# A change to a kernel

A Trainium2 kernel in raw Bass. Each change is traced through the code before it is run; then its result is given, and at the end why.

## The inputs

The reference program's inputs, by name, type and shape:

~~~text
x: float32 [4, 1024, 512]
ctx_1024: float32 [4, 64, 512]
fside_Bx16xSxS2_0: float32 [4, 16, 1024, 64]
L0_xattn_wq: float32 [512, 1024]
L0_xattn_bq: float32 [1024]
L0_xattn_wk: float32 [512, 1024]
L0_xattn_bk: float32 [1024]
L0_xattn_wv: float32 [512, 1024]
L0_xattn_bv: float32 [1024]
L0_xattn_wo: float32 [1024, 512]
L0_xattn_bo: float32 [512]
L0_xattn_ln_g: float32 [512]
L0_xattn_ln_b: float32 [512]
L1_xattn_ln1_g: float32 [512]
L1_xattn_ln1_b: float32 [512]
L1_xattn_ln2_g: float32 [512]
L1_xattn_ln2_b: float32 [512]
L1_xattn_ln3_g: float32 [512]
L1_xattn_ln3_b: float32 [512]
L1_xattn_a1_wq: float32 [512, 512]
L1_xattn_a1_wk: float32 [512, 512]
L1_xattn_a1_wv: float32 [512, 512]
L1_xattn_a1_wo: float32 [512, 512]
L1_xattn_a1_bo: float32 [512]
L1_xattn_a2_wq: float32 [512, 512]
L1_xattn_a2_wk: float32 [512, 512]
L1_xattn_a2_wv: float32 [512, 512]
L1_xattn_a2_wo: float32 [512, 512]
L1_xattn_a2_bo: float32 [512]
L1_xattn_ff_w1: float32 [512, 4096]
L1_xattn_ff_b1: float32 [4096]
L1_xattn_ff_w2: float32 [2048, 512]
L1_xattn_ff_b2: float32 [512]
L1_xattn_d_q1: float32 [1]
L1_xattn_d_k1: float32 [1]
L1_xattn_d_v1: float32 [1]
L1_xattn_d_w1: float32 [1]
L1_xattn_d_q2: float32 [1]
L1_xattn_d_k2: float32 [1]
L1_xattn_d_v2: float32 [1]
L1_xattn_d_w2: float32 [1]
~~~

## The kernel

This version passes the check below. Parts that the changes do not touch are left out, as marked.

~~~python
from contextlib import ExitStack
import concourse.bass as bass
from concourse import mybir
F32 = mybir.dt.float32
F32R = mybir.dt.float32r
BF16 = mybir.dt.bfloat16
FP16 = mybir.dt.float16
ALU = mybir.AluOpType
ACT = mybir.ActivationFunctionType
AX = mybir.AxisListType.X
P = 128
B, S, D = 4, 1024, 512
SC = 64
# ... lines 14 to 16 left out
NC = S // CH
NT = CH // P
# ... lines 19 to 32 left out
F_ORDER = ("g0", "a0", "g1", "d0", "a1", "g2", "d1", "a2", "g3", "d2", "a3", "d3")
F_STEPS = [(g[0], int(g[1]), i) for g in F_ORDER for i in range(4)]
F_AT = {step: k for k, step in enumerate(F_STEPS)}
NF = len(F_STEPS)
PIECES = 2 * len(F_ORDER)
F_RING = 3
PIECE_END = [4 * (v // 2) + (3 if F_ORDER[v // 2][0] == "d" else 2 * (v % 2) + 1) for v in range(PIECES)]
LAG_T = 5
# ... lines 41 to 44 left out
class Plan:
    def __init__(self, ends, late=range(0)):
        self.ends = ends
        self.late = late
def host_quarters(in_A, in_S, m_slots):
# ... lines 50 to 56 left out
    for s in range(M_SLOTS):
        ends.append(first + 4 * in_S + 4 * sum(1 for m in m_slots if m <= s))
    assert ends[-1] == 4 * NF
    return Plan(ends, range(start, start + S_SLOTS))
FROM_S = host_quarters(0, 28, [s for s in range(M_SLOTS) if s not in (16, 21)])
FROM_A = host_quarters(8, 18, (0, 1, 2, 3, 4, 6, 10, 11, 12, 13, 15, 16, 18, 20))
ALONE = Plan([4 * (k + 1) for k in range(NF)])
def begins_in_A(n):
    return n % NC == NC - 1 and n < CHUNKS - 1
def host_plan(n):
    return FROM_A if begins_in_A(n) else FROM_S
def steps_ending(plan, i):
# ... lines 69 to 81 stand in the diff
        for v in range(PIECES):
            if begins_in_A(n):
# ... lines 84 to 90 stand in the diff
def block_order():
    order, slot = [], {}
    for b in range(B):
        first = [(NC * b + c, name) for c in range(NC) for name in ("M0", "N0", "M1", "N1", "q1", "k1", "v1")]
        later = [(NC * b + c, name) for c in range(NC) for name in ("o1", "q2", "o2")]
        for i, key in enumerate(first):
            slot[key] = (1, 0, 2)[i % 3]
        for key in later:
            slot[key] = 1 if key[1] == "q2" else 0
        order += first + later
    nth, count = {}, [0] * 3
    for key in order:
        count[slot[key]] += 1
        nth[key] = count[slot[key]]
    return order, slot, nth
# ... lines 106 to 112 stand in the diff
        return B * int(name[1]) + n // NC
    if name[0] == "N":
        return 8 + B * int(name[1]) + n // NC
    return KEPT[name]
def occupant_before(key):
    same = [k for k in BLOCKS[:BLOCKS.index(key)] if SLOT[k] == SLOT[key]]
    return same[-1] if same else None
def bank_fills():
# ... lines 121 to 127 left out
    for b in range(B):
# ... lines 129 to 137 left out
        for n in range(NC * b, NC * b + NC):
# ... lines 139 to 141 left out
            fills += [("o1", n, t, t % 2) for t in range(NT)]
            fills += [("h2T", n, k, 2 + k) for k in range(KT)]
            fills += [("q2", n, m, m) for m in range(HG)]
            for t in range(NT):
                fills += [("s2", n, t, (4, 2)[t % 2]), ("p2T", n, t, 0), ("a2", n, t, 1)]
            fills += [("o2", n, t, (4, 5, 2, 3)[t]) for t in range(NT)]
# ... lines 148 to 150 left out
    place, count = {}, [0] * 8
    for *key, bank in fills:
        place[tuple(key)] = (bank, count[bank])
        count[bank] += 1
# ... lines 155 to 158 left out
SPLITS = ["k0a", "k0b", "v0a", "v0b", "o0a", "o0b", "k2", "v2", "q1", "k1", "v1"]
RAWS = ["k0a", "k0b", "q0a", "q0b", "v0a", "v0b", "o0a", "o0b", "k2", "v2", "q1", "k1", "v1"]
# ... lines 161 to 165 left out
    def __init__(self, sem, keys, by=1):
        self.sem = sem
        self.value = {key: by * (n + 1) for n, key in enumerate(keys)}
    def at(self, key):
        return self.value[key]
def build(nc, a, out):
    ctx = ExitStack()
    with ctx:
        def sb(name, shape, dt=F32):
            return ctx.enter_context(nc.sbuf_tensor(name, shape, dt))
        def sem(name):
            return ctx.enter_context(nc.semaphore(name))
        def signal(name, keys, by=1):
            return Signal(sem(name), keys, by)
        def scope(items):
            with ExitStack() as s:
                return [s.enter_context(nc.sbuf_tensor(n, sh, dt)) for n, sh, dt in items]
        def dram(name, shape, dt=F32):
            return nc.dram_tensor(name, shape, dt, kind="Internal").ap()
        kept = dram("kept", (22, 2, P, 2048))
        pieces = dram("pieces", (PIECES, 2, P, 1024))
# ... lines 187 to 189 left out
        rows = {n: sb(f"row_{n}", [P, a[n].shape[0]]) for n in
                ("L0_xattn_bo", "L0_xattn_ln_g", "L0_xattn_ln_b", "L1_xattn_a1_bo", "L1_xattn_a2_bo", "L1_xattn_ff_b2")}
        cols = {n: sb(f"col_{n}", [P, a[n].shape[0] // P]) for n in
# ... lines 193 to 220 left out
        (raw0, raw1, ps_hi0, ps_hi1, ps_lo0, ps_lo1, ctx_sb, ctxT_hi, ctxT_lo, k0_hi, k0_lo, v0_hi, v0_lo, bq_hi, bq_lo,
         wq_hi, wq_lo, st_hi0, st_hi1, st_lo0, st_lo1, crow_all, k2q, v2q, pq0, pq1) = scope(
# ... lines 223 to 225 left out
            + [(f"{n}0_{part}", [P, PAIRS, B * SC], F32R) for n in "kv" for part in ("hi", "lo")]
            + [(f"bq_{part}", [P, PAIRS, P], F32R) for part in ("hi", "lo")]
            + [(f"wq_{part}", [P, PAIRS, D], F32R) for part in ("hi", "lo")]
# ... lines 229 to 235 left out
        fourth = scope([("fw_hi3", [P, 1024], F32R), ("fw_lo3", [P, 1024], F32R)])
# ... lines 237 to 241 left out
        h3_hi = sb("h3_hi", [P, KT, CH], F32R)
        h3_lo = sb("h3_lo", [P, KT, CH], F32R)
        w0_hi = sb("w0_hi", [P, 4, 512], F32R)
        w0_lo = sb("w0_lo", [P, 4, 512], F32R)
        (prep_raw, prep_hi, prep_lo) = scope([("prep_raw", [P, 4, 512], F32), ("prep_hi", [P, 4, 512], F32R),
                                              ("prep_lo", [P, 4, 512], F32R)])
        u_hi = sb("u_hi", [P, 4, CH], F32R)
        u_lo = sb("u_lo", [P, 4, CH], F32R)
# ... lines 250 to 255 stand in the diff
        fw_hi.append(fourth[0])
        fw_lo.append(fourth[1])
        (_, w1_hi, w1_lo) = scope([("pad_w1", [P, 28 * 256], F32), ("w1_hi", [P, 4, 512], F32R), ("w1_lo", [P, 4, 512], F32R)])
        (z,) = scope([("z", [P, NT, D], F32)])
        bufs = scope([(f"e0_{i}", [P, 8, SC], F32) for i in range(4)]
                     + [("p0_hi0", [P, CH], F32R), ("p0_hi1", [P, CH], F32R), ("p0_lo0", [P, CH], F32R), ("p0_lo1", [P, CH], F32R)]
                     + [(f"fbias{i}", [P, 8, SC], F32) for i in range(3)] + [("crow", [P, H * SC], F32)])
        e0, p0_hi, p0_lo, fbias, crow = bufs[0:4], bufs[4:6], bufs[6:8], bufs[8:11], bufs[11]
        (_, qt0, qt1) = scope([("pad_qt", [P, NT, D], F32), ("qt0", [P, CH], F32), ("qt1", [P, CH], F32)])
        qt = [qt0, qt1]
        NE, NH = 5, 3
        bufs = scope([(f"e1_{i}", [P, S], F32) for i in range(NE)] + [(f"w1b_{i}", [P, S], FP16) for i in range(NH)]
                     + [(f"w1T_{i}", [P, KEYT, P], BF16) for i in range(8)] + [("q1_turned", [P, HG, CH], BF16)])
        e1, w1b, w1T, q1_turned = bufs[:NE], bufs[NE:NE + NH], bufs[NE + NH:-1], bufs[-1]
        bufs = scope([(f"e2_{i}", [P, H, SC], F32) for i in range(NT)] + [("q2T", [P, HG, CH], BF16)]
# ... lines 271 to 286 left out
        shifted = signal("shifted", [("k0", q) for q in range(4)] + [("v0", q) for q in range(4)])
        ctxT_hi_done = signal("ctxT_hi_done", range(2))
        wq_hi_done = signal("wq_hi_done", range(PAIRS))
        st_hi_done = signal("st_hi_done", [g + (i,) for g in GROUPS for i in range(4)])
        group_stored = [sem(f"group_stored{i}") for i in range(2)]
        small_stored = signal("small_stored", ["crow", "k2s", "v2s"], 16)
        kv2_rounded = signal("kv2_rounded", [("k2", 0), ("k2", 1), ("v2", 0), ("v2", 1)])
        prep_loaded = signal("prep_loaded", PREP, 16)
# ... lines 295 to 300 stand in the diff
        f_loaded = [sem(f"f_loaded{i}") for i in range(F_RING + 1)]
        fbias_loaded = [sem(f"fbias_loaded{i}") for i in range(3)]
        batch_loaded = signal("batch_loaded", range(B), 7 * 16)
        q1_turned_loaded = signal("q1_turned_loaded", range(CHUNKS), 32)
        p0_used = signal("p0_used", [(n, i) for n in chunks for i in range(NT)])
        w1T_used = signal("w1T_used", [(n, g) for n in chunks for g in range(UNITS // 4) if g % 4 < 3])
        xhi_done = signal("xhi_done", [(n, k) for n in chunks for k in range(KT)])
        fbias_ready = signal("fbias_ready", [(n, i) for n in chunks for i in range(STEPS0)])
# ... lines 309 to 314 left out
        norms = [(j, n, t) for ns in batches for part in ((0, 1), (2, 3)) for n in ns
                 for js in ((part,) if part[0] == 0 else ((2,), (3,))) for t in range(NT) for j in js]
        var_ready = signal("var_ready", norms)
        rstd_ready = signal("rstd_ready", norms)
        z_keys = [(j, n, t) for ns in batches for part in ((1,), (2, 3)) for n in ns for j in part for t in range(NT)]
        z_ready = signal("z_ready", z_keys)
        bias_added = signal("bias_added", [key for ns in batches for part in (("bo",), ("a1_bo", "a2_bo", "ff_b2"))
                                           for n in ns for key in [(row, n) for row in part]])
# ... lines 323 to 326 left out
        rounded = signal("rounded", [key for ns in batches for keys in (
            [[(kind, n, m) for kind in ("q1", "k1", "v1") for m in range(4)] for n in ns],
            [[("q2", n, m) for m in range(4)] for n in ns]) for ks in keys for key in ks])
# ... lines 330 to 347 left out
        def wait_filled(eng, key):
            i, n = FILL[key]
            eng.wait_ge(filled[i], n + 1)
        def wait_emptied(eng, key):
            i, n = FILL[key]
            eng.wait_ge(emptied[i], n + 1)
        def wait_block(eng, key):
            eng.wait_ge(w_loaded[SLOT[key]], 32 * NTH[key])
        def wait_block_used(eng, key):
            n, name = key
            if name == "N0":
                eng.wait_ge(p0_used.sem, p0_used.at((n, NT - 1)))
            else:
# ... lines 361 to 372 stand in the diff
            return first_in_S(n) + S_SLOTS
        def xs(n, t):
            return x[:, n % 3 * NT + t, :]
        def by_batch(bank_ap):
            return bank_ap.rearrange("p (m b s) -> p b m s", m=2, b=B)
        def of_head(rows_ap, q, h):
            return rows_ap.rearrange("p b (m h s) -> p b m h s", h=2, s=SC)[:, :, 2 * q:2 * q + 2, h, :]
        block = ctx.enter_context(nc.Block())
        SOURCE = {"k0a": ("L0_xattn_wk", 0, 0), "k0b": ("L0_xattn_wk", 0, 512), "v0a": ("L0_xattn_wv", 0, 0),
                  "v0b": ("L0_xattn_wv", 0, 512), "q0a": ("L0_xattn_wq", 0, 0), "q0b": ("L0_xattn_wq", 0, 512),
                  "o0a": ("L0_xattn_wo", 0, 0), "o0b": ("L0_xattn_wo", 512, 0), "q1": ("L1_xattn_a1_wq", 0, 0),
                  "k1": ("L1_xattn_a1_wk", 0, 0), "v1": ("L1_xattn_a1_wv", 0, 0), "o1": ("L1_xattn_a1_wo", 0, 0),
                  "q2": ("L1_xattn_a2_wq", 0, 0), "k2": ("L1_xattn_a2_wk", 0, 0), "v2": ("L1_xattn_a2_wv", 0, 0),
                  "o2": ("L1_xattn_a2_wo", 0, 0)}
        for j in range(4):
            SOURCE[f"a{j}"] = ("L1_xattn_ff_w1", 0, 512 * j)
            SOURCE[f"g{j}"] = ("L1_xattn_ff_w1", 0, FF + 512 * j)
            SOURCE[f"d{j}"] = ("L1_xattn_ff_w2", 512 * j, 0)
        def source(name):
            w, row, col = SOURCE[name]
            return a[w][row:row + 512, col:col + 512].rearrange("(k p) n -> p k n", p=P)
        def flat(t):
            return t[:].bitcast(F32).rearrange("p k n -> p (k n)")
        @block.sync
        def _(sp):
            def load_raw(name):
                r = RAWS.index(name)
                if r >= 2:
                    last = RAWS[r - 2]
                    if last in SPLITS:
                        sp.wait_ge(split_done.sem, split_done.at(last))
                    else:
                        wait_filled(sp, ("wqT", 3 if last == "q0a" else 7))
                sp.dma_start(raw[r % 2][:], source(name)).then_inc(raw_loaded[r % 2].sem, 16)
            def keep_split(name):
                i = SPLITS.index(name) % 2
                sp.wait_ge(split_done.sem, split_done.at(name))
                sp.dma_start(kept[KEPT[name], 0], flat(ps_hi[i])).then_inc(split_kept.sem, 16)
                sp.dma_start(kept[KEPT[name], 1], flat(ps_lo[i])).then_inc(split_kept.sem, 16)
            def store_rows_M(half, j):
                g = GROUPS.index(("M", half, j))
                wait_emptied(sp, ("M", half, j, 1, 1))
                for part, st in enumerate((st_hi, st_lo)):
                    sp.dma_start(kept[B * half:B * half + B, part, :, 512 * j:512 * j + 512].rearrange("b p n -> p b n"),
                                 st[g % 2][:].bitcast(F32)).then_inc(group_stored[g % 2], 16)
            def store_rows_N(m):
                g = GROUPS.index(("N", m))
                wait_emptied(sp, ("N", m, 1, 1))
                r = 8 + B * (m // 4)
                for part, st in enumerate((st_hi, st_lo)):
                    for h in range(2):
                        for odd in range(2):
                            dst = kept[r:r + B, part, 64 * h:64 * h + 64, 512 * (m % 4):512 * (m % 4) + 512]
                            sp.dma_start(dst.rearrange("(g o) p n -> o p g n", o=2)[odd],
# ... lines 427 to 460 left out
            def load_block(key):
                n, name = key
                last = occupant_before(key)
                if last is not None:
                    wait_block_used(sp, last)
                if name == "q2":
                    wait_filled(sp, ("a1", n, HG - 1))
                if SLOT[key] == 2 and n >= NC:
                    wait_filled(sp, ("f", NC * (n // NC) - 2, NF - 1))
                if name in PREP:
                    wait_prep_kept(sp, name)
                s = SLOT[key]
                sp.dma_start(flat(w_hi[s]), kept[kept_row(key), 0]).then_inc(w_loaded[s], 16)
                sp.dma_start(flat(w_lo[s]), kept[kept_row(key), 1]).then_inc(w_loaded[s], 16)
            def load_piece(n, v):
                r = PIECE_SLOT[n, v]
# ... lines 477 to 488 stand in the diff
                        if PIECE_END[v] == k and after is not None:
                            if not (begins_in_A(after[0]) and after[1] in (0, 8, 9)):
                                load_piece(*after)
            def load_x(n):
                i = n % 3
                if n >= 3:
                    sp.wait_ge(out_stored[i].sem, out_stored[i].at(n - 3))
                b, c = divmod(n, NC)
# ... lines 497 to 511 left out
            def load_batch(b):
# ... lines 513 to 517 left out
                                 ).then_inc(batch_loaded.sem, 16)
                for h in range(2):
                    src = v2s[b * SC:b * SC + SC, :].rearrange("s (m h d) -> h s m d", h=2, d=DH)[h]
                    sp.dma_start(v2[64 * h:64 * h + 64, :, DH * h:DH * h + DH], src).then_inc(batch_loaded.sem, 16)
            def load_prep(name):
                p = PREP.index(name)
                if p > 0:
                    sp.wait_ge(prep_lo_done.sem, prep_lo_done.at(PREP[p - 1]))
                sp.dma_start(prep_raw[:], source(name)).then_inc(prep_loaded.sem, 16)
# ... lines 527 to 540 stand in the diff
                    load_batch(b)
                    load_x(n)
                for i in range(3):
                    load_fbias(n, i)
                if n == 0:
                    load_block((0, "M0"))
                    load_block((0, "N0"))
                    load_block((0, "M1"))
# ... lines 549 to 571 stand in the diff
                if c == 0:
                    load_block((n + 1, "M0"))
                    load_block((n + 1, "N0"))
                    load_block((n + 1, "M1"))
                elif n > NC:
# ... lines 577 to 584 stand in the diff
                    turn_queries(n - 1)
            def turn_queries(n):
                for h in range(2):
                    sp.dma_start(q1_turned[64 * h:64 * h + 64, :, :], q1[n % NC][64 - 64 * h:128 - 64 * h, :, :]
                                 ).then_inc(q1_turned_loaded.sem, 16)
# ... lines 590 to 599 stand in the diff
            def middle(n):
                last_of_batch = n % NC == NC - 1
                if n == 0:
                    for v in range(F_RING):
                        load_piece(0, v)
                for s in range(M_SLOTS):
                    if n >= 1:
# ... lines 607 to 612 stand in the diff
                        wait_block_used(sp, (n, "q2"))
                        turn_queries(n + 1)
                    if s == 10 and last_of_batch and n + 1 < CHUNKS:
                        load_block((n + 1, "M0"))
                    if s == 18 and n + 1 < CHUNKS:
                        if last_of_batch:
                            load_block((n + 1, "N0"))
                if n >= 1:
                    store_out(n - 1)
# ... lines 622 to 641 left out
        def _(pool):
# ... lines 643 to 647 left out
            for i, name in enumerate(SPLITS):
                pool.wait_ge(split_hi_done.sem, split_hi_done.at(name))
                r = RAWS.index(name) % 2
                pool.tensor_tensor(ps_lo[i % 2][:], raw[r][:], ps_hi[i % 2][:].bitcast(F32), ALU.subtract
                                   ).then_inc(split_done.sem, 1)
            def prep_low(name):
                pool.wait_ge(prep_hi_done.sem, prep_hi_done.at(name))
                pool.tensor_tensor(prep_lo[:], prep_raw[:], prep_hi[:].bitcast(F32), ALU.subtract
                                   ).then_inc(prep_lo_done.sem, 1)
# ... lines 657 to 659 left out
            def add_bias(n, bias):
                xc = x[:, n % 3 * NT:n % 3 * NT + NT, :]
                row = rows[bias][:].rearrange("p (o d) -> p o d", o=1).broadcast_to((P, NT, D))
                pool.tensor_tensor(xc, xc, row, ALU.add).then_inc(bias_added.sem, 1)
            def cross(n):
# ... lines 665 to 671 left out
                for i in range(STEPS0 + 2):
                    if i < STEPS0:
                        number = n * STEPS0 + i
                        half = i // NT
                        pool.wait_ge(fbias_loaded[number % 3], 16 * (number // 3 + 1))
                        f = fbias[number % 3][:].rearrange("p h s -> p (h s)")
                        pool.tensor_tensor(f, f, crow[:, 512 * half:512 * half + 512], ALU.add).then_inc(fbias_ready.sem, 1)
                    m = i - 2
                    if m >= 0:
                        pool.wait_ge(sum0_ready.sem, sum0_ready.at((n, m)))
                        pool.sem_inc(waits_over, 1)
# ... lines 683 to 690 stand in the diff
                    rsqrt(0, n, t)
                    rsqrt(1, n, t)
                    host(A_TAIL + t)
# ... lines 694 to 701 stand in the diff
                    wait_filled(pool, ("p1T", n, u - NH))
# ... lines 703 to 709 stand in the diff
                        pool.wait_ge(u_hi_done.sem, u_hi_done.at((n, j, m)))
                        pool.tensor_tensor(u_lo[:, m, :], gate[:, m, :], u_hi[:, m, :].bitcast(F32), ALU.subtract
                                           ).then_inc(u_lo_done.sem, 1)
            def self_attention(n):
                for s in range(S_SLOTS):
                    u = s - 2
# ... lines 716 to 723 stand in the diff
                        feed(n - 1, host_plan(n - 1), first_in_S(n) + s)
            def middle(n):
                def host(s):
                    if n >= 1:
# ... lines 728 to 733 stand in the diff
                        pool.wait_ge(z_ready.sem, z_ready.at((2, n, NT - 1)))
                        add_bias(n, "L1_xattn_a2_bo")
                for s in range(2 * NT):
                    host(2 * NT + 2 + s)
                    t = s - 1
                    if 0 <= t < NT:
                        pool.wait_ge(sum2_ready.sem, sum2_ready.at((n, t)))
                        pool.sem_inc(waits_over, 1)
# ... lines 742 to 766 left out
        def _(act):
# ... lines 768 to 779 left out
            def split_high(name):
                i, r = SPLITS.index(name), RAWS.index(name)
                act.wait_ge(raw_loaded[r % 2].sem, raw_loaded[r % 2].at(name))
                if i >= 2:
                    last = SPLITS[i - 2]
                    if last in SPLIT_END:
                        wait_filled(act, SPLIT_END[last])
                    else:
                        act.wait_ge(split_kept.sem, split_kept.at(last))
                act.activation(ps_hi[i % 2][:], raw[r % 2][:], ACT.Copy).then_inc(split_hi_done.sem, 1)
            def shift_pairs(kind, q, hi, bias, factor):
                key = (kind, q)
                wait_filled(act, key)
                for m in (2 * q, 2 * q + 1):
                    part = bank(bank_of(key))[:, 256 * (m % 2):256 * (m % 2) + 256]
                    act.activation(hi[:, m, :], part, ACT.Identity, bias=bias[:, m:m + 1], scale=factor)
                    ins = act.activation(part, part, ACT.Identity, bias=bias[:, m:m + 1], scale=factor)
                ins.then_inc(shifted.sem, 1)
            def high_rows_M(half, j):
                g = GROUPS.index(("M", half, j))
                if g >= 2:
                    wait_group_stored(act, g - 2)
                for i in range(4):
                    key = ("M", half, j, i // 2, i % 2)
                    wait_filled(act, key)
                    act.activation(of_head(st_hi[g % 2][:], i // 2, i % 2), by_batch(bank(bank_of(key))), ACT.Copy
                                   ).then_inc(st_hi_done.sem, 1)
            def high_rows_N(m):
                g = GROUPS.index(("N", m))
                wait_group_stored(act, g - 2)
                for pair in range(2):
                    for h in range(2):
                        key = ("N", m, pair, h)
                        wait_filled(act, key)
                        act.activation(st_hi[g % 2][:, 2 * h + pair, :], bank(bank_of(key)), ACT.Copy).then_inc(st_hi_done.sem, 1)
# ... lines 815 to 822 left out
            for i in range(2):
                wait_filled(act, ("ctxT", i))
                act.activation(ctxT_hi[:, 2 * i:2 * i + 2, :], bank(bank_of(("ctxT", i))).rearrange("p (k t) -> p k t", k=2),
                               ACT.Copy).then_inc(ctxT_hi_done.sem, 1)
# ... lines 827 to 829 left out
            for m in range(PAIRS):
                wait_filled(act, ("wqT", m))
                act.activation(wq_hi[:, m, :], bank(bank_of(("wqT", m))), ACT.Copy).then_inc(wq_hi_done.sem, 1)
            split_high("v0a")
            split_high("v0b")
            for i in range(8):
                key = ("crow", i // 2, i % 2)
                wait_filled(act, key)
                act.activation(of_head(crow_all[:], i // 2, i % 2), by_batch(bank(bank_of(key))), ACT.Copy, scale=0.5
# ... lines 839 to 860 left out
            def prep_high(name):
                p = PREP.index(name)
                act.wait_ge(prep_loaded.sem, prep_loaded.at(name))
                if p > 0:
                    wait_prep_kept(act, PREP[p - 1])
                act.activation(prep_hi[:], prep_raw[:], ACT.Copy).then_inc(prep_hi_done.sem, 1)
            def affine(key, hi, view=lambda v: v, **kw):
                i = bank_of(key)
                wait_filled(act, key)
                act.activation(hi, view(bank(i)), ACT.Identity, **kw)
                act.activation(bank(i), bank(i), ACT.Identity, **kw).then_inc(hi_done.sem, 1)
            def norm_T(kind, n, g, bias, hi):
                for k in range(KT):
                    affine((kind, n, k), hi[:, k, :], scale=cols[g][:, k:k + 1], bias=cols[bias][:, k:k + 1])
            def quantise(key, inv_delta):
# ... lines 876 to 882 stand in the diff
                        if m == 0 and (j > 0 or n > 0):
                            wait_filled(act, ("f", n if j else n - 1, F_AT["d", j - 1 if j else 3, 3]))
                        wait_emptied(act, ("f", n, k))
                        act.activation(u_hi[:, m, :], gate[:, m, :], ACT.Copy).then_inc(u_hi_done.sem, 1)
                for k in steps_due(plan, 1, i):
                    kind, j, m = F_STEPS[k]
                    if kind == "g":
                        key = ("f", n, k)
# ... lines 891 to 900 left out
            def cross(n):
# ... lines 902 to 905 left out
                for k in range(KT):
                    wait_filled(act, ("xT", n, k))
                    act.activation(ht_hi[:, k, :], bank(bank_of(("xT", n, k))), ACT.Copy).then_inc(xhi_done.sem, 1)
                for i in range(STEPS0 + 2):
                    if i < STEPS0:
                        act.wait_ge(s0_ready.sem, s0_ready.at((n, i)))
                        act.activation(e0[i % 4][:], e0[i % 4][:], ACT.Exp).then_inc(e0_done.sem, 1)
                    m = i - 2
                    if m >= 0:
                        wait_filled(act, ("p0T", n, m))
                        if 0 <= m - 2 < NT:
                            act.wait_ge(p0_used.sem, p0_used.at((n, m - 2)))
# ... lines 918 to 928 stand in the diff
                host(A_TAIL + NT)
                host(A_TAIL + NT + 1)
# ... lines 931 to 939 stand in the diff
                        act.wait_ge(maxed1.sem, maxed1.at((n, s)))
                        act.activation(nb1[:, s % 4:s % 4 + 1], mx1[:, s % 4:s % 4 + 1], ACT.Copy,
                                       scale=nscale[:, 0:1]).then_inc(nb_ready.sem, 1)
                        act.wait_ge(nb_ready.sem, nb_ready.at((n, s)))
                        if s >= NE:
                            act.wait_ge(w1_ready.sem, w1_ready.at((n, s - NE)))
                        i = bank_of(("s1", n, s))
                        act.activation(e1[s % NE][:], psum[:, i:i + 2, :].rearrange("p i n -> p (i n)"), ACT.Exp,
                                       bias=nb1[:, s % 4:s % 4 + 1], scale=scale[:, 0:1],
                                       accum_out=sum1[:, s % 8:s % 8 + 1]).then_inc(emptied[i], 1)
# ... lines 950 to 957 stand in the diff
            def weighted_high(n, hg):
                affine(("a1", n, hg), ht_hi[:, hg, :], scale=unit_v[:, 0:1])
            def middle(n):
                def host(s):
                    if n >= 1:
# ... lines 963 to 968 stand in the diff
                        norm_T("h2T", n, "L1_xattn_ln2_g", "L1_xattn_ln2_b", ht_hi)
                    quantise(("q2", n, m), inv[:, 4:5])
                for s in range(NT + 3):
                    host(2 * NT + 2 + s)
                    if s < NT:
                        wait_emptied(act, ("s2", n, s))
                        act.activation(e2[s][:], e2[s][:], ACT.Exp, scale=scale[:, 1:2]).then_inc(e2_done.sem, 1)
                    t = s - 3
# ... lines 977 to 993 left out
        def _(dve):
# ... lines 995 to 1021 left out
            def lo_part(lo, v, hi):
                return dve.tensor_tensor(lo, v, hi.bitcast(F32), ALU.subtract)
# ... lines 1024 to 1032 left out
            def low_rows_M(half, j):
                g = GROUPS.index(("M", half, j)) % 2
# ... lines 1035 to 1039 left out
            def low_rows_N(m):
                g = GROUPS.index(("N", m)) % 2
# ... lines 1042 to 1046 left out
            def take_rounded(key, buf, dst):
                wait_emptied(dve, key)
                link(dve.tensor_scalar(dst, buf, -ROUND, Q_HIGH, ALU.add, ALU.min))
                landed()
                return dve.tensor_scalar(dst, dst, Q_LOW, None, ALU.max)
# ... lines 1052 to 1069 left out
            for i in range(2):
                dst = k2q[:, 2 * i:2 * i + 2, :].rearrange("p m t -> p (m t)")
                take_rounded(("k2", i), pq[i][:], dst).then_inc(kv2_rounded.sem, 1)
# ... lines 1073 to 1076 left out
            def quantise(key, dst):
                r = rounds[0]
                rounds[0] += 1
                take_rounded(key, qt[r % 2][:], dst).then_inc(rounded.sem, 1)
            def quantise_turned(key, dst):
# ... lines 1082 to 1087 left out
                link(dve.tensor_scalar(dst[0:64], buf[64:128, :], Q_LOW, None, ALU.max))
                landed()
                dve.tensor_scalar(dst[64:128], buf[0:64, :], Q_LOW, None, ALU.max).then_inc(rounded.sem, 1)
# ... lines 1091 to 1103 left out
            def normalise(j, n, t):
                dve.wait_ge(rstd_ready.sem, rstd_ready.at((j, n, t)))
                dve.tensor_scalar(z[:, t, :], xs(n, t), mv[:, t, 0:1], rstd[:, t:t + 1],
                                  ALU.subtract, ALU.mult).then_inc(z_ready.sem, 1)
# ... lines 1108 to 1112 left out
            def feed(n, plan, i):
                for k in steps_due(plan, 1, i):
# ... lines 1115 to 1126 left out
            def cross(n):
# ... lines 1128 to 1135 left out
                for i in range(STEPS0 + 2):
                    if i < STEPS0:
# ... lines 1138 to 1149 left out
                        dve.tensor_tensor(e, e, top, ALU.subtract).then_inc(s0_ready.sem, 1)
# ... lines 1151 to 1165 left out
                for t in range(NT):
# ... lines 1167 to 1172 left out
                    link(dve.scalar_tensor_tensor(xt, xt, mv[:, t, 0:1], rows["L0_xattn_ln_g"][:], ALU.subtract, ALU.mult))
# ... lines 1174 to 1181 left out
                if n % NC == NC - 1 and n > NC:
                    wait_filled(dve, ("f", NC * (n // NC) - 1, PIECE_END[6]))
# ... lines 1184 to 1228 left out
            def middle(n):
# ... lines 1230 to 1233 left out
                for s in range(NT + 2):
                    host(s)
                    if s < NT:
                        residual_variance("o1", 2, n, s, EPS1)
                    if 1 <= s <= NT:
                        normalise(2, n, s - 1)
                for m in range(HG):
# ... lines 1241 to 1243 left out
                    quantise(("q2", n, m), q2T[:, m, :])
                for s in range(2 * NT):
                    host(2 * NT + 2 + s)
                    if s < NT:
# ... lines 1248 to 1254 left out
                        emptied_bank(dve.tensor_tensor(e2[s][:], sc, top, ALU.subtract), key)
# ... lines 1256 to 1276 left out
                    if 0 <= t < NT:
                        if t == 0:
                            dve.wait_ge(bias_added.sem, bias_added.at(("a2_bo", n)))
                        residual_variance("o2", 3, n, t, EPS1)
# ... lines 1281 to 1296 left out
        def _(pe):
# ... lines 1298 to 1303 left out
            def wait_bank(i, key):
                n = sum(1 for k in FILL if FILL[k][0] == i and ORDER[k] < ORDER[key])
# ... lines 1306 to 1308 left out
            def three(o, s_hi, s_lo, m_hi, m_lo, first, last):
                pe.matmul(o, s_hi, m_hi, start=first, stop=False)
                pe.matmul(o, s_hi, m_lo, start=False, stop=False)
                return pe.matmul(o, s_lo, m_hi, start=False, stop=last)
            def nothing(k):
                pass
            def context_features(key, name, m, columns):
                i = SPLITS.index(name) % 2
# ... lines 1317 to 1341 left out
            for m in range(PAIRS):
                name = ("q0a", "q0b")[m // 4]
                r = RAWS.index(name) % 2
# ... lines 1345 to 1354 left out
            def three_of_heads(fills, parts):
                for i, (first, last) in enumerate(((True, False), (False, False), (False, True))):
                    for h in range(2):
                        s_hi, s_lo, m_hi, m_lo = parts(slice(64 * h, 64 * h + 64))
                        ins = pe.matmul(fills[h], (s_hi, s_hi, s_lo)[i], (m_hi, m_lo, m_hi)[i], start=first, stop=last)
                        if last:
                            yield ins
            def keys_of_pairs(keys, m, parts):
                for key in keys:
                    wait_empty(key)
                for i in range(2):
                    o = [bank(bank_of(key))[:, 256 * i:256 * i + 256] for key in keys]
                    ins = list(three_of_heads(o, lambda p: (*parts(p, m + i), k0_hi[p, m + i, :], k0_lo[p, m + i, :])))
# ... lines 1368 to 1386 left out
            for m in range(PAIRS):
                name = ("o0a", "o0b")[m // 4]
                i = SPLITS.index(name) % 2
# ... lines 1390 to 1392 left out
                for pair in range(2):
# ... lines 1394 to 1397 left out
                    ins = list(three_of_heads([bank(bank_of(key)) for key in keys], lambda p: (
# ... lines 1399 to 1405 left out
            i = SPLITS.index("v2") % 2
# ... lines 1407 to 1422 left out
            def token_major(o, block_key, t, hi, lo, first=True, last=True, wait=nothing):
                s = SLOT[block_key]
                q = slice(t * P, t * P + P)
                for k in range(KT):
                    wait(k)
                    ins = three(o, hi(k, q), lo(k, q), w_hi[s][:, k, :], w_lo[s][:, k, :], first and k == 0, last and k == KT - 1)
# ... lines 1429 to 1444 left out
            def feed(n, plan, i):
                for quarter in range(plan.ends[i - 1] if i else 0, plan.ends[i]):
# ... lines 1447 to 1453 left out
                    if kind == "d":
# ... lines 1455 to 1459 left out
                        r = PIECE_SLOT[n, v]
                        w = [t[r][:].rearrange("p (k n) -> p k n", n=512)[:, k % 2, :] for t in (fw_hi, fw_lo)]
                        ts = slice(m * P, m * P + P)
                        ins = three(o, u_hi[:, k, ts], u_lo[:, k, ts], w[0], w[1], k == 0, k == KT - 1)
                    else:
# ... lines 1465 to 1469 left out
                        r = PIECE_SLOT[n, v]
                        cs = slice(m % 2 * P, m % 2 * P + P)
                        w = [t[r][:].rearrange("p (k n) -> p k n", n=256)[:, k, cs] for t in (fw_hi, fw_lo)]
# ... lines 1473 to 1536 left out
            def self_attention(n):
                last = n // NC * NC + NC - 1
                pe.wait_ge(rounded.sem, rounded.at(("v1", last, 3)))
# ... lines 1540 to 1542 left out
                for s in range(S_SLOTS):
# ... lines 1544 to 1562 left out
                    g, part = divmod(s - LAG_T - 4, 4)
                    if 0 <= g < UNITS // 4 and part < 2:
                        hg, t = divmod(g, 4)
                        key = ("a1", n, hg)
                        if part == 0:
# ... lines 1568 to 1570 left out
                        for k in range(4 * part, 4 * part + 4):
# ... lines 1572 to 1575 left out
                        if part == 1:
# ... lines 1577 to 1582 left out
            def middle(n):
# ... lines 1584 to 1588 left out
                for t in range(NT + 2):
                    host(t)
                    if t < NT:
                        key = ("o1", n, t)
                        if t == 0:
                            wait_block(pe, (n, "o1"))
                            wait_emptied(pe, ("a1", n, HG - 1))
                        wait_empty(key)
                        done(token_major(bank(bank_of(key)), (n, "o1"), t, of_ht_hi, of_ht_lo), key)
                    if t >= 2:
                        norm_T("h2T", 2, n, t - 2)
                for m in range(HG):
                    host(NT + 2 + m)
                    key = ("q2", n, m)
                    if m == 0:
                        wait_block(pe, (n, "q2"))
                    wait_empty(key)
                    done(feature_major(key, (n, "q2"), m, when_split("h2T", n, m == 0)), key)
                for s in range(2 * NT):
                    host(2 * NT + 2 + s)
                    if s < NT:
                        key = ("s2", n, s)
                        if s == 0:
                            pe.wait_ge(batch_loaded.sem, batch_loaded.at(n // NC))
                            pe.wait_ge(rounded.sem, rounded.at(("q2", n, HG - 1)))
# ... lines 1614 to 1639 left out
                    if t >= 0:
                        key = ("o2", n, t)
                        if t == 0:
                            wait_block(pe, (n, "o2"))
# ... lines 1644 to 1647 left out
                        done(token_major(bank(bank_of(key)), (n, "o2"), t, of_ht_hi, of_ht_lo), key)
# ... lines 1649 to 1667 left out
def kernel(**inputs):
# ... lines 1669 to 1673 left out
    for name in NAMES:
        v = np.ascontiguousarray(inputs[name])
        arrays[f"in_{name}"] = v
        aps[SHORT.get(name, name)] = nc.dram_tensor(f"in_{name}", v.shape, mybir.dt.from_np(v.dtype), kind="ExternalInput").ap()
# ... lines 1678 to 1680 left out
~~~

## The check

Each version is built for the chip and then run in the instruction-level simulator with its race detector on. The run must end, and the outputs must be finite and agree with the reference within bounds. A version can fail by a data race, a semaphore race, a deadlock, NaN or inf, wrong values, a read of memory that it has not written, or a refusal by the build. The simulator fills memory that was never written with NaN and refuses most reads of bytes that still belong to an earlier tile.

## Change 1, to the kernel above

~~~diff
--- before.py
+++ after.py
@@ -69,13 +69,15 @@
     if not 0 <= i < len(plan.ends):
         return range(0)
     return range(plan.ends[i - 1] // 4 if i else 0, plan.ends[i] // 4)
-LAG_HIGH, LAG_LOW = 2, 3
+LAG_HIGH, LAG_LOW, LAG_KEEP = 2, 3, 4
 def steps_due(plan, lag, i):
     def ended(i):
-        last = max(j - (lag if j in plan.late else 1) for j in range(i - 3, i + 1))
+        last = max(j - (lag if j in plan.late else 1) for j in range(i - lag, i + 1))
         last = min(last, len(plan.ends) - 1)
         return plan.ends[last] // 4 if last >= 0 else 0
     return range(ended(i - 1), ended(i))
+def pieces_due(plan, lag, i):
+    return [v + F_RING for k in steps_due(plan, lag, i) for v in range(PIECES - F_RING) if PIECE_END[v] == k]
 def piece_order():
     slot, nth, last, count, latest = {}, {}, {}, [0] * 4, [None] * 4
     for n in range(CHUNKS):
@@ -84,7 +86,7 @@
                 i = (3, 2)[v % 2] if v < 8 else (v - 8) % 3
             else:
                 i = (v + 1) % 3
-            count[i] += 1
+            count[i] += n > 0
             slot[n, v], nth[n, v], last[n, v] = i, count[i], latest[i]
             latest[i] = (n, v)
     return slot, nth, last, {key: after for after, key in last.items() if key is not None}
@@ -106,7 +108,8 @@
 BLOCKS, SLOT, NTH = block_order()
 PIECE_SLOT, PIECE_NTH, PIECE_LAST, PIECE_NEXT = piece_order()
 KEPT = {"q1": 16, "k1": 17, "v1": 18, "o1": 19, "q2": 20, "o2": 21}
-PREP = ["o1", "q2", "o2"] + list(F_ORDER)
+PREP = ["o1", "q2", "o2"]
+PREP_IN = {0: ["o1", "q2"], 1: ["o2"]}
 def kept_row(key):
     n, name = key
     if name[0] == "M":
@@ -250,6 +253,7 @@
         gate = sb("gate", [P, 4, CH])
         w2_hi, w2_lo = scope([("w2_hi", [P, 4, 512], F32R), ("w2_lo", [P, 4, 512], F32R)])
         fw_hi, fw_lo = [], []
+        unsplit = scope([(f"unsplit{i}", [P, 1024], F32) for i in range(2 * F_RING)])[1::2]
         for i in range(F_RING):
             fw_hi.append(sb(f"fw_hi{i}", [P, 1024], F32R))
             fw_lo.append(sb(f"fw_lo{i}", [P, 1024], F32R))
@@ -295,6 +299,11 @@
         prep_hi_done = signal("prep_hi_done", PREP)
         prep_lo_done = signal("prep_lo_done", PREP)
         prep_kept = sem("prep_kept")
+        raw_piece_loaded = [signal(f"raw_piece_loaded{i}", [v for v in range(PIECES) if PIECE_SLOT[0, v] == i], 16)
+                            for i in range(F_RING)]
+        piece_hi_done = signal("piece_hi_done", range(PIECES))
+        piece_lo_done = signal("piece_lo_done", range(PIECES))
+        piece_kept = [signal(f"piece_kept{i}", [v for v in range(PIECES) if PIECE_SLOT[0, v] == i], 32) for i in range(F_RING)]
         x_loaded = [signal(f"x_loaded{i}", [n for n in chunks if n % 3 == i], 16) for i in range(3)]
         out_stored = [signal(f"out_stored{i}", [n for n in chunks if n % 3 == i], 16) for i in range(3)]
         w_loaded = [sem(f"w_loaded{i}") for i in range(3)]
@@ -361,12 +370,18 @@
                 last = {"M0": ("s0", n, NT - 1), "M1": ("s0", n, STEPS0 - 1), "N1": ("o0", n, NT - 1)}
                 wait_filled(eng, last.get(name, (name, n, 3)))
         def wait_prep_kept(eng, name):
-            eng.wait_ge(prep_kept, 16 * sum(2 if p in KEPT else 4 for p in PREP[:PREP.index(name) + 1]))
+            eng.wait_ge(prep_kept, 32 * (PREP.index(name) + 1))
         def wait_group_stored(eng, g):
             dmas = sum(GROUP_DMAS[GROUPS[i][0]] for i in range(g % 2, g + 1, 2))
             eng.wait_ge(group_stored[g % 2], 16 * dmas)
         def wait_piece(eng, n, v):
-            eng.wait_ge(f_loaded[PIECE_SLOT[n, v]], 32 * PIECE_NTH[n, v])
+            if n == 0:
+                eng.wait_ge(piece_lo_done.sem, piece_lo_done.at(v))
+            else:
+                eng.wait_ge(f_loaded[PIECE_SLOT[n, v]], 32 * PIECE_NTH[n, v])
+        def wait_piece_kept(eng, v):
+            kept_in = piece_kept[PIECE_SLOT[0, v]]
+            eng.wait_ge(kept_in.sem, kept_in.at(v))
         def first_in_S(n):
             return NC * A_SLOTS if begins_in_A(n - 1) else 0
         def first_in_M(n):
@@ -477,12 +492,33 @@
                 if PIECE_LAST[n, v] is not None:
                     before, piece = PIECE_LAST[n, v]
                     wait_filled(sp, ("f", before, PIECE_END[piece]))
+                if n == 0:
+                    if v >= F_RING:
+                        wait_piece_kept(sp, v - F_RING)
+                    w, row, col = SOURCE[F_ORDER[v // 2]]
+                    if F_ORDER[v // 2][0] == "d":
+                        src = a[w][row + 256 * (v % 2):row + 256 * (v % 2) + 256, :]
+                    else:
+                        src = a[w][:, col + 256 * (v % 2):col + 256 * (v % 2) + 256]
+                    n_cols = src.shape[1]
+                    sp.dma_start(unsplit[r][:].rearrange("p (k n) -> p k n", n=n_cols),
+                                 src.rearrange("(k p) n -> p k n", p=P)).then_inc(raw_piece_loaded[r].sem, 16)
+                    return
                 if r == F_RING:
                     wait_filled(sp, ("a1", n, HG - 1))
-                wait_prep_kept(sp, F_ORDER[v // 2])
+                if n == 1 and v >= PIECES - F_RING:
+                    wait_piece_kept(sp, v)
                 sp.dma_start(fw_hi[r][:].bitcast(F32), pieces[v, 0]).then_inc(f_loaded[r], 16)
                 sp.dma_start(fw_lo[r][:].bitcast(F32), pieces[v, 1]).then_inc(f_loaded[r], 16)
+            def keep_piece(v):
+                r = PIECE_SLOT[0, v]
+                sp.wait_ge(piece_lo_done.sem, piece_lo_done.at(v))
+                sp.dma_start(pieces[v, 0], fw_hi[r][:].bitcast(F32)).then_inc(piece_kept[r].sem, 16)
+                sp.dma_start(pieces[v, 1], fw_lo[r][:].bitcast(F32)).then_inc(piece_kept[r].sem, 16)
             def feed(n, plan, i):
+                if n == 0:
+                    for v in pieces_due(plan, LAG_KEEP, i):
+                        keep_piece(v)
                 for k in steps_ending(plan, i):
                     for v in range(PIECES):
                         after = PIECE_NEXT.get((n, v))
@@ -527,14 +563,7 @@
             def keep_prep(name):
                 sp.wait_ge(prep_lo_done.sem, prep_lo_done.at(name))
                 for part, t in enumerate((prep_hi, prep_lo)):
-                    if name in KEPT:
-                        sp.dma_start(kept[KEPT[name], part], flat(t)).then_inc(prep_kept, 16)
-                    else:
-                        v = 2 * F_ORDER.index(name)
-                        for i in range(2):
-                            src = t[:, 2 * i:2 * i + 2, :] if name[0] == "d" else t[:, :, 256 * i:256 * i + 256]
-                            dst = pieces[v + i, part].rearrange("p (k n) -> p k n", n=512 if name[0] == "d" else 256)
-                            sp.dma_start(dst, src.bitcast(F32)).then_inc(prep_kept, 16)
+                    sp.dma_start(kept[KEPT[name], part], flat(t)).then_inc(prep_kept, 16)
             def cross(n):
                 b, c = divmod(n, NC)
                 if c == 0:
@@ -549,23 +578,18 @@
                 if c == 0:
                     load_x(n + 1)
                 if n < NC:
-                    load_prep(PREP[4 * n])
+                    load_prep(PREP_IN[n][0])
                 for i in range(3, 7):
                     load_fbias(n, i)
                 load_block((n, "N1"))
-                if n < NC:
-                    keep_prep(PREP[4 * n])
-                    load_prep(PREP[4 * n + 1])
                 load_fbias(n, 7)
                 load_block((n, "q1"))
                 load_block((n, "k1"))
-                if n < NC:
-                    keep_prep(PREP[4 * n + 1])
-                    load_prep(PREP[4 * n + 2])
                 load_block((n, "v1"))
                 if n < NC:
-                    keep_prep(PREP[4 * n + 2])
-                    load_prep(PREP[4 * n + 3])
+                    keep_prep(PREP_IN[n][0])
+                    if n == 0:
+                        load_prep(PREP_IN[n][1])
                 else:
                     for s in range(A_SLOTS):
                         feed(NC * b - 1, FROM_A, A_SLOTS * c + s)
@@ -577,8 +601,8 @@
                     wait_filled(sp, ("q1", n, 3))
                     for v in (8, 9):
                         load_piece(NC * b - 1, v)
-                if n < NC:
-                    keep_prep(PREP[4 * n + 3])
+                if n == 0:
+                    keep_prep(PREP_IN[n][1])
                 if c == NC - 1:
                     wait_block_used(sp, (n, "k1"))
                     sp.wait_ge(rounded.sem, rounded.at(("q1", n, 3)))
@@ -590,10 +614,6 @@
             def self_attention(n):
                 load_block((n, "o1"))
                 for s in range(S_SLOTS):
-                    if n == 0 and s % 8 == 0 and s // 8 < len(PREP) - 8:
-                        load_prep(PREP[8 + s // 8])
-                    if n == 0 and s % 8 == 7 and s // 8 < len(PREP) - 8:
-                        keep_prep(PREP[8 + s // 8])
                     if n >= 1:
                         feed(n - 1, host_plan(n - 1), first_in_S(n) + s)
                 load_block((n, "q2"))
@@ -607,6 +627,9 @@
                         feed(n - 1, host_plan(n - 1), first_in_M(n) + s)
                     if s == 2 and begins_in_A(n):
                         load_piece(n, 0)
+                    if n == 0 and s == 8:
+                        for v in range(F_RING):
+                            keep_piece(v)
                     if s == 4:
                         load_block((n, "o2"))
                     if s == 12 and not last_of_batch:
@@ -683,8 +706,6 @@
                         e = e0[m % 4][:]
                         r = rr[m % 2][:, 0:8].rearrange("p (g o) -> p g o", o=1).broadcast_to((P, 8, SC))
                         pool.tensor_tensor(e, e, r, ALU.mult).then_inc(p0_ready.sem, 1)
-                    if n < NC and i == 2:
-                        prep_low(PREP[4 * n])
                     host(1 + i)
                 host(A_TAIL - 1)
                 for t in range(NT):
@@ -694,8 +715,8 @@
                 host(A_TAIL + NT)
                 host(A_TAIL + NT + 1)
                 if n < NC:
-                    for i in range(1, 4):
-                        prep_low(PREP[4 * n + i])
+                    for name in PREP_IN[n]:
+                        prep_low(name)
             def scale_unit(n, u):
                 pool.wait_ge(rec_ready.sem, rec_ready.at((n, u // 2)))
                 if u >= NH:
@@ -703,7 +724,15 @@
                 pool.sem_inc(waits_over, 1)
                 pool.tensor_scalar(w1b[u % NH][:], e1[u % NE][:], rec1[:, u % 8:u % 8 + 1], HALF,
                                    ALU.mult, ALU.add).then_inc(w1_ready.sem, 1)
+            def piece_low(v):
+                r = PIECE_SLOT[0, v]
+                pool.wait_ge(piece_hi_done.sem, piece_hi_done.at(v))
+                pool.tensor_tensor(fw_lo[r][:], unsplit[r][:], fw_hi[r][:].bitcast(F32), ALU.subtract
+                                   ).then_inc(piece_lo_done.sem, 1)
             def feed(n, plan, i):
+                if n == 0:
+                    for v in pieces_due(plan, LAG_LOW, i):
+                        piece_low(v)
                 for k in steps_due(plan, LAG_LOW, i):
                     kind, j, m = F_STEPS[k]
                     if kind == "a":
@@ -716,8 +745,6 @@
                     if u == 8:
                         pool.wait_ge(z_ready.sem, z_ready.at((1, n, NT - 1)))
                         add_bias(n, "L1_xattn_a1_bo")
-                    if n == 0 and u % 8 == 4 and u // 8 < len(PREP) - 8:
-                        prep_low(PREP[8 + u // 8])
                     if 0 <= u < UNITS:
                         scale_unit(n, u)
                     if n >= 1:
@@ -728,6 +755,9 @@
                         feed(n - 1, host_plan(n - 1), first_in_M(n) + s)
                 for s in range(2 * NT + 2):
                     host(s)
+                    if n == 0 and s == NT + 2:
+                        for v in range(F_RING):
+                            piece_low(v)
                     if s < NT:
                         rsqrt(2, n, s)
                     if s == NT:
@@ -876,7 +906,14 @@
                 r = rounds[0]
                 rounds[0] += 1
                 round_up(key, qt[r % 2][:], inv_delta, (rounded.sem, r - 1) if r >= 2 else None)
+            def piece_high(v):
+                r = PIECE_SLOT[0, v]
+                act.wait_ge(raw_piece_loaded[r].sem, raw_piece_loaded[r].at(v))
+                act.activation(fw_hi[r][:], unsplit[r][:], ACT.Copy).then_inc(piece_hi_done.sem, 1)
             def feed(n, plan, i):
+                if n == 0:
+                    for v in pieces_due(plan, LAG_HIGH, i):
+                        piece_high(v)
                 for k in steps_due(plan, LAG_HIGH, i):
                     kind, j, m = F_STEPS[k]
                     if kind == "a":
@@ -918,11 +955,9 @@
                         elif m - 2 >= NT:
                             wait_filled(act, ("o0", n, m - 2 - NT))
                         act.activation(p0_hi[m % 2][:], bank(1), ACT.Copy).then_inc(phi_done.sem, 1)
-                    if n < NC and i == 1:
-                        prep_high(PREP[4 * n])
                     host(1 + i)
                 if n < NC:
-                    prep_high(PREP[4 * n + 1])
+                    prep_high(PREP_IN[n][0])
                 for s in range(A_TAIL - 1, A_TAIL + NT):
                     host(s)
                 norm_T("h1T", n, "L1_xattn_ln1_g", "L1_xattn_ln1_b", ht_hi)
@@ -931,9 +966,8 @@
                 for i, kind in enumerate(("q1", "k1", "v1")):
                     for m in range(4):
                         quantise((kind, n, m), inv[:, i:i + 1])
-                if n < NC:
-                    prep_high(PREP[4 * n + 2])
-                    prep_high(PREP[4 * n + 3])
+                if n == 0:
+                    prep_high(PREP_IN[n][1])
             def self_attention(n):
                 for s in range(S_SLOTS):
                     if s < UNITS:
@@ -950,8 +984,6 @@
                     hg, at = divmod(s - LAG_T - 18, 16)
                     if hg >= 0 and at == 0:
                         weighted_high(n, hg)
-                    if n == 0 and s % 8 == 3 and s // 8 < len(PREP) - 8:
-                        prep_high(PREP[8 + s // 8])
                     if n >= 1:
                         feed(n - 1, host_plan(n - 1), first_in_S(n) + s)
                 weighted_high(n, HG - 1)
@@ -963,6 +995,9 @@
                         feed(n - 1, host_plan(n - 1), first_in_M(n) + s)
                 for s in range(NT + 2):
                     host(s)
+                    if n == 0 and s == NT + 1:
+                        for v in range(F_RING):
+                            piece_high(v)
                 for m in range(HG):
                     host(NT + 2 + m)
                     if m == 0:
~~~

### Trace

1. Hunks in order.
- `LAG_KEEP = 4`, a `steps_due` window of `i - lag`, and new `pieces_due`.
- `count[i] += n > 0`: chunk 0 no longer counts on `f_loaded`.
- `PREP` shrinks to o1, q2, o2; `PREP_IN` is new.
- `unsplit`: six scoped [P,1024] F32 tensors, odd ones kept.
- Signals `raw_piece_loaded`, `piece_hi_done`, `piece_lo_done`, `piece_kept`.
- `wait_prep_kept`, `wait_piece` and new `wait_piece_kept`.
- `load_piece` has a chunk 0 branch; `keep_piece` is added; SP `feed` keeps pieces.
- Prep calls move in SP, Pool and ACT `cross` and leave `self_attention`.
- `middle(0)` gains `piece_high`, `piece_low` and `keep_piece` for v = 0..2; Pool and ACT `feed` gain the same for later pieces.

2. Does the new window alter the old lags? For lag 2 and a late i, the candidates are i-2, and i-2 again from j = i-1 when that one is not late. Dropping j = i-3 removes at most i-4, so nothing changes. Lag 3 keeps its window. At the first late index L, lag 4 gives L-2 through j = L-1, and this holds until i = L+3 gives L-1. The result is monotone. Sound.

3. Addresses of `unsplit`. The scope frees before `fw_hi0, fw_lo0, fw_hi1, ...` are allocated, each 4096 bytes per partition. Under the stack allocation that the kernel's scopes rely on, `unsplit1` lies at +4096, which is `fw_lo[0]`; `unsplit3` at +12288 is `fw_lo[1]`; `unsplit5` is `fw_lo[2]`. `piece_low` subtracts in place at identical addresses, in an elementwise operation, after ACT has read the raw data (`piece_hi_done`). Space does not grow.

4. Contents. For "d", the source is 256 rows by 512 columns, viewed k=2, n=512. For "a" and "g" it is 512 rows by 256 columns, k=4, n=256. Both are 1024 elements and match the views `n=512` and `n=256` in PE `feed`. ACT Copy into F32R and a Pool subtract in SBUF are legal, and no PSUM operand reaches Pool.

5. Prep. In cross(0) SP issues load o1, keep o1, load q2, then keep q2 after the next blocks. ACT `prep_high("q2")` waits 32 on `prep_kept`. Pool runs `prep_low` for o1, then q2. SP's keep of o1 waits for Pool after the norms, but v1 is already requested by then, so quantising can go on. In cross(1), o2 waits 64. The first load of o2 as a block waits 96, which precedes later use of `u_hi`, `u_lo` and `gate` through PE. No cycle appears, and each increment past a threshold follows a wait on that threshold.

6. First pieces. `(v + 1) % 3` puts v=0,1,2 in slots 1,2,0. SP loads them at the start of middle(0). ACT converts at s=5, Pool at its s=6, SP keeps at s=8. Slots 0 and 1 overlie `w2_hi` and `w2_lo`; the last slot 2 block of batch 0 is (1,"q1"), and SP waited for `rounded` of q1 in cross(1). Closed.

7. Middle trips: can SP wait for a keep it has not issued? `load_piece(0, v+3)` waits for kept(v). Keep(v) is due four late slots after step PIECE_END[v-3]. PIECE_END runs 1,3,5,7,9,11,15,15,17,19,21,23,27,27,... The smallest gap is 4 steps (v=9: 19-15). FROM_S puts 28 steps into S. From the printed a1 indices and HG=4, there are 16 groups, so S runs to about slot 70 and 4 steps take some ten slots. The keep comes first. In M the lag is one slot and the gap four steps. The exact S distribution is left out.

8. Is a piece split before PE wants it? The tightest in S is piece 9, loaded when step 15 ends and used at step 18. That is two whole steps, near five slots, while Pool acts at +3. Piece 15 is loaded when step 27 ends, due in M slot 0 and used in slot 2. Piece 21 is loaded in slot 11, split in slot 12 and used in slot 14. The order of `piece_lo_done` is 0..23, since PIECE_END never falls. Slot 21 of M ends no step, so all due work is flushed. No deadlock shows.

9. Now the last trips. Which waits protect a slot whose keep DMA still reads it? Within chunk 0, `wait_piece_kept(sp, v - F_RING)` does. The largest argument is 23-3 = 20. Keeps of 21, 22 and 23 therefore get no wait there.

10. Follow piece 22. Its slot is 23 % 3 = 2. Its keep is due after PIECE_END[19] = 39, at M slot 12 of middle(1): `sp.dma_start(pieces[v, 0], fw_hi[r]...)` and the `fw_lo` twin read slot 2 and increment `piece_kept[2]`.

11. Who overwrites slot 2 next? `begins_in_A(1)` is true, so for chunk 1, v=1 gives `(3, 2)[1]` = 2. Hence PIECE_NEXT[(0,22)] = (1,1), which is not among (0, 8, 9). Step 47 ends at M slot 20, and SP calls `load_piece(1, 1)`. Its waits are `wait_filled(sp, ("f", 0, 47))`; r=2 is not F_RING; and `if n == 1 and v >= PIECES - F_RING` is false for v=1. It then writes `fw_hi[2]` and `fw_lo[2]` by DMA.

12. Does anything else order the keep before this write? The last wait on `piece_kept[2]` so far is for v=19, at load (0,22). The PE wait covers the matmul reads, and PE waited on `piece_lo_done`, never on the keep. The next wait on `piece_kept[2]` that covers 22 is at load (1,22), too late. Queue order is left. The Trainium skill's page "DMA: Bandwidth & Descriptors" says completion is not FIFO per issuing engine and that the ordering an author has is the completion semaphore. It does grant that within one queue of one SDMA engine a later completion implies the earlier read is finished. That makes real damage unlikely here, but it is no semaphore ordering.

13. Siblings: (0,21) in slot 1 is followed by (1,9), and (0,23) in slot 0 by (1,8). Neither load waits on kept(21) or kept(23), since v is 9 and 8. The guard `v >= PIECES - F_RING` protects only the DRAM read of pieces 21..23. DRAM pieces 0..20 are covered by the waits in chunk 0.

14. Other semaphores. `raw_piece_loaded[r]` gets its next increment only after PE, hence Pool and ACT, consumed the last one. `piece_kept[r]` gets its next 32 after the former wait. `f_loaded` starts at chunk 1 with count 1. These are clean.

15. Weighing. Values, lags, shapes and aliases hold up. One defect remains on every schedule as a missing edge: the keep DMA of piece 22 reads slot 2 while the load of (1,1) writes it, with no wait on the keep's semaphore between. Eight slots lie between them, so values would likely be right, but a detector that goes by ordering should report a data race. The doubt is whether it counts one queue's DMAs as ordered for a read followed by a write. The forecast is a data race on `fw_hi[2]`/`fw_lo[2]`.

Verdict before the run: it fails with a data race (chance of passing: 36 in 100).

### Result

The version passed the check. It also gave the right result on a Trainium2 chip.

## Why change 1 passed

A near version deadlocked:

~~~text
DeadlockException: Deadlock detected!
simulate(): machine quiescent with 24 timeline(s) still parked — deadlock:
  core 0 I-11383: parked on SemWait { wait: SyncWait { sync_type: semaphore, id: 178, ant_name: Some("hi_done"), wait_mode: sem_ge_imm, wait_value: Some(29), wait_reg: None }, receive_overhead_ns: 7 }
  core 0 I-2218: parked on SemWait { wait: SyncWait { sync_type: semaphore, id: 142, ant_name: Some("piece_hi_done"), wait_mode: sem_ge_imm, wait_value: Some(19), wait_reg: None }, receive_overhead_ns: 35 }
[cut]
~~~

From that version to this one:

~~~diff
--- before.py
+++ after.py
@@ -507,7 +507,6 @@
                 if r == F_RING:
                     wait_filled(sp, ("a1", n, HG - 1))
-                if n == 1:
-                    for last in range(PIECES - F_RING, PIECES):
-                        wait_piece_kept(sp, last)
+                if n == 1 and v >= PIECES - F_RING:
+                    wait_piece_kept(sp, v)
                 sp.dma_start(fw_hi[r][:].bitcast(F32), pieces[v, 0]).then_inc(f_loaded[r], 16)
                 sp.dma_start(fw_lo[r][:].bitcast(F32), pieces[v, 1]).then_inc(f_loaded[r], 16)
~~~

The easiest place to break is the first load of chunk 1, `if s == 2 and begins_in_A(n): load_piece(n, 0)`, reached in `middle(1)` while chunk 0 is still being fed. In M, FROM_S does step 28+s up to slot 15, so slot 2 ends step 30. Piece 18 is loaded only when step 31 ends (`PIECE_END[15]`), in slot 3. Pieces 21 to 23 come later still, and SP itself issues their keeps.

The near version made every load with `n == 1` wait for keeps 21, 22 and 23. SP would stop at slot 2 on increments that it has yet to issue. The message fits: a timeline is parked on `piece_hi_done` at 19, which is `at(18)`; piece 18 never came. That SP is among the parked timelines is likely, as its line is cut.

Here `if n == 1 and v >= PIECES - F_RING: wait_piece_kept(sp, v)` waits only before the DRAM read of the same piece. Pieces 0 to 20 were already waited for in chunk 0.

The keep of piece 22 and load (1,1) share slot 2 with no wait on the keep's semaphore between. Both are on SP's queue and split over 128 partitions. The DMA page's rule, that on one engine's queue a later completion implies the earlier read is done, likely explains the clean detector.

The trace in hindsight. Step 12 rightly found no wait on the keep's semaphore between the two DMAs and stated the same-queue rule that a later completion implies the earlier read is finished. Step 15 then made the missing wait into a race, on the assumption that the detector ignores this rule. The keep reads SBUF and the load writes it, both from SP and both over `[P, 1024]` tiles, so this is read before write, the case that rule speaks to; the page's warning about stale data concerns a read after a write. Step 15 named this doubt, then ruled against it.

No step visited `load_piece(n, 0)` at `s == 2`. Step 7 asked whether SP can wait for a keep it has not issued, but only for loads within chunk 0. The guard's `v >= PIECES - F_RING` is what lets that early load through; step 13 treated the narrow guard only as a gap. The siblings in step 13, slots 1 and 0, pass for the same likely reason as piece 22. The recounted slots and PIECE_END values hold.

To carry over. When a load waits for a store that the same queue issues, find the earliest load that meets the wait and check that the store is already issued. Before calling a reused buffer a race, separate a read followed by a write on one DMA queue from a write followed by a read.
